# A change to a kernel

A Trainium2 kernel in raw Bass. Each change is traced through the code before it is run; then its result is given, and at the end why.

## The inputs

From the reference program:

~~~python
kernel_name = 'mk_cond_resid_d1_seqx_r2_4bcdfd'
_drawn_inputs = setup_inputs
def setup_inputs(seed: int=0):
    np.random.seed(seed)
    _w = jnp.asarray
    def _rec_inputs():
        import jax
        import jax.numpy as jnp
        _rk = jax.random.key(seed)
        x = 4.136e-05 + 0.9999 * jax.random.normal(jax.random.fold_in(_rk, 1), (32, 512, 512), jnp.float32)
        _lenS = 512 - jax.random.randint(jax.random.fold_in(_rk, 7), (32,), 0, max(1, 512 // 4) + 1, jnp.int32)
        _lenS2 = 512 - jax.random.randint(jax.random.fold_in(_rk, 8), (32,), 0, max(1, 512 // 4) + 1, jnp.int32)
        cond_1024 = -0.00608245 + 1.00131 * jax.random.normal(jax.random.fold_in(_rk, 11), (32, 512), jnp.float32)
        return (x, cond_1024)
    x, cond_1024 = _rec_inputs()
    def _L0_cond_setup():
        import jax, jax.numpy as jnp
        import numpy as np
        B, T, D_IN, V_IN, E = (64, 128, 512, 512, 512)
        key = jax.random.key(seed)
        ks = jax.random.split(key, 16)
        s = 0.01
        return {'video': jax.random.normal(ks[0], (B, V_IN), jnp.float32), 'seq': jax.random.normal(ks[1], (B, T, D_IN), jnp.float32), 'W_z': jax.random.normal(ks[2], (D_IN, E), jnp.float32) * s, 'U_z': jax.random.normal(ks[3], (E, E), jnp.float32) * s, 'C_z': jax.random.normal(ks[4], (V_IN, E), jnp.float32) * s, 'b_z': jnp.zeros((E,), jnp.float32), 'W_r': jax.random.normal(ks[5], (D_IN, E), jnp.float32) * s, 'U_r': jax.random.normal(ks[6], (E, E), jnp.float32) * s, 'C_r': jax.random.normal(ks[7], (V_IN, E), jnp.float32) * s, 'b_r': jnp.zeros((E,), jnp.float32), 'W': jax.random.normal(ks[8], (D_IN, E), jnp.float32) * s, 'U': jax.random.normal(ks[9], (E, E), jnp.float32) * s, 'C': jax.random.normal(ks[10], (V_IN, E), jnp.float32) * s, 'b': jnp.zeros((E,), jnp.float32)}
    _L0_cond_all = _L0_cond_setup()
    _L0_cond_in = {k: v for k, v in _L0_cond_all.items() if k in ('W_z', 'U_z', 'C_z', 'b_z', 'W_r', 'U_r', 'C_r', 'b_r', 'W', 'U', 'C', 'b')}
    del _L0_cond_all
    return {'x': x, 'cond_1024': cond_1024, 'L0_cond_W_z': _L0_cond_in['W_z'], 'L0_cond_U_z': _L0_cond_in['U_z'], 'L0_cond_C_z': _L0_cond_in['C_z'], 'L0_cond_b_z': _L0_cond_in['b_z'], 'L0_cond_W_r': _L0_cond_in['W_r'], 'L0_cond_U_r': _L0_cond_in['U_r'], 'L0_cond_C_r': _L0_cond_in['C_r'], 'L0_cond_b_r': _L0_cond_in['b_r'], 'L0_cond_W': _L0_cond_in['W'], 'L0_cond_U': _L0_cond_in['U'], 'L0_cond_C': _L0_cond_in['C'], 'L0_cond_b': _L0_cond_in['b']}
def setup_inputs(seed=0):
    import zlib
    import numpy as np
    out = dict(_drawn_inputs(seed))
    spreads = {'L0_cond_b_z': (0.0, 0.8), 'L0_cond_b_r': (0.0, 0.8), 'L0_cond_b': (0.0, 0.1)}
    factors = {'L0_cond_W_z': 3.823,
     'L0_cond_U_z': 8.0,
     'L0_cond_C_z': 4.656,
     'L0_cond_W_r': 8.0,
     'L0_cond_U_r': 8.0,
     'L0_cond_C_r': 8.0}
    for name, (base, spread) in spreads.items():
        noise = np.random.default_rng([zlib.crc32(name.encode()), seed]).standard_normal(out[name].shape)
        drawn = base * np.exp(spread * noise) if base else spread * noise
        out[name] = jnp.asarray(drawn.astype(out[name].dtype))
    for name, factor in factors.items():
        out[name] = (out[name] * factor).astype(out[name].dtype)
    return out
~~~

## The kernel

This version passes the check below.

~~~python
import concourse.bass as bass
from concourse import mybir
from contextlib import ExitStack
def conditioned_gru_residual_kernel(nc, x, cond, W_z, U_z, C_z, b_z, W_r, U_r, C_r, b_r, W_h, U_h, C_h, b_h, out):
    f32, f16, bf16, i32 = mybir.dt.float32, mybir.dt.float16, mybir.dt.bfloat16, mybir.dt.int32
    ALU, ACT, AX = mybir.AluOpType, mybir.ActivationFunctionType, mybir.AxisListType
    B, T, D = x.shape
    E = U_z.shape[1]
    P = 128
    J = P // B
    Q = P // B
    N = E // J
    G = 3
    R, Z, C = 0, 1, 2
    BANK = 512
    SET = 4
    BLOCK = 8
    BODY = 8
    BUFS = 4
    OUTS = 2
    STEPS = BLOCK * BODY
    PASSES = T // STEPS
    SLOTS = 4
    HALVES = 2
    PARTS = ((0, 0), (0, 1), (1, 0))
    GROUPS = Q * len(PARTS)
    BEFORE_C = 3
    OUT_BEFORE_X = 2
    ROUND = 32
    POW = 14
    LEAST = 2.0 ** -60
    SETS = T // SET
    TOTAL_STEP, POWER_STEP, DOWN_STEP = 0, 1, 2
    SUM_STEP, WHOLE_STEP, HIGH_STEP, TURN_AHEAD = 0, 1, 2, 3
    UZ, UR = G, G + 1
    SPLITS = (R, Z, C, UZ, UR)
    GATES = 2
    W_GATES, W_C, U_GATES = 0, 1, 2
    SCALES = ((R, Z), (C,), (UZ, UR))
    SCALE_OF = {g: k for k, group in enumerate(SCALES) for g in group}
    assert D == E and J * N == E and Q * B == N and T % STEPS == 0
    x_rows = x.rearrange("b (n t) (j e) -> n j b t e", t=BLOCK, j=J)
    out_rows = out.rearrange("b (n t) (j e) -> n j b t e", t=BLOCK, j=J)
    ctx = ExitStack()
    with ctx:
        def sb(name, shape, dt=f32):
            return ctx.enter_context(nc.sbuf_tensor(name, shape, dt))
        def sem(name):
            return ctx.enter_context(nc.semaphore(name))
        u = sb("u", [P, G, Q, E])
        w_stage = sb("w_stage", [P, G, Q, E])
        w = [sb(n, [P, G, Q, E], f16) for n in ("w_hi", "w_lo")]
        uz = [sb(n, [P, Q, E], f16) for n in ("uz_hi", "uz_lo")]
        ur = [sb(n, [P, Q, E], f16) for n in ("ur_hi", "ur_lo")]
        h_hi, h_lo = sb("h_hi", [P, N], f16), sb("h_lo", [P, N], f16)
        gates_up, gates_down, gates_minus = sb("gates_up", [P, 1]), sb("gates_down", [P, 1]), sb("gates_minus", [P, 1])
        c_w = sb("c_w", [P, G, Q, E])
        x_nat = [sb(f"x_nat{n}", [P, BLOCK, N]) for n in range(BUFS)]
        result = [sb(f"result{n}", [P, BLOCK, N]) for n in range(OUTS)]
        x_abs = sb("x_abs", [P, SET * N], bf16)
        x_sum = sb("x_sum", [P, 3])
        x_pow, x_up, x_down = ([sb(f"{n}{k}", [P, c]) for k in range(2)] for n, c in (("x_pow", 1), ("x_up", 1), ("x_down", 2)))
        x_whole = [sb(f"x_whole{k}", [P, SET * N]) for k in range(2)]
        table = sb("table", [P, 1])
        x_parts = [sb(f"x_parts{k}", [P, SET * N, 2], f16) for k in range(2)]
        x_t = sb("x_t", [P, SET, N, 2], f16)
        row_sum, all_sum = sb("row_sum", [P, B]), sb("all_sum", [P, B])
        w_top = sb("w_top", [P, len(SPLITS)])
        w_pow, w_up, w_down = (sb(n, [P, len(SCALES)]) for n in ("w_pow", "w_up", "w_down"))
        state = sb("state", [P, SLOTS, N])
        h_t = sb("h_t", [P, N])
        reset = sb("reset", [P, N])
        reset_t = sb("reset_t", [P, N])
        gate_r, gate_z, gate_c = sb("gate_r", [P, N]), sb("gate_z", [P, N]), sb("gate_c", [P, N])
        keep, kept, taken = sb("keep", [P, N]), sb("kept", [P, N]), sb("taken", [P, N])
        cond_nat = sb("cond_nat", [P, N])
        cond_t = sb("cond_t", [P, N])
        bias = sb("bias", [P, G, N])
        base = sb("base", [P, G, N])
        zeros = sb("zeros", [P, BANK], f16)
        banks = [ctx.enter_context(nc.psum_tensor(f"banks{k}", [P, GATES, BANK], f32)) for k in range(2)]
        c_bank = ctx.enter_context(nc.psum_tensor("c_bank", [P, HALVES, BANK], f32))
        p_bank = [ctx.enter_context(nc.psum_tensor(f"p_bank{k}", [P, BANK], f32)) for k in range(2)]
        def cell(k, g):
            return banks[k][:, g, 0:N]
        s_state_zero, s_zeros = sem("s_state_zero"), sem("s_zeros")
        s_cond_in, s_bias_in = sem("s_cond_in"), sem("s_bias_in")
        s_c_in, s_w_in, s_u_in = ([sem(f"{n}{g}") for g in range(G)] for n in ("s_c_in", "s_w_in", "s_u_in"))
        s_cond_t, s_base_mm, s_base, s_bits = sem("s_cond_t"), sem("s_base_mm"), sem("s_base"), sem("s_bits")
        x_in = [sem(f"x_in{n}") for n in range(BUFS)]
        result_out = [sem(f"result_out{n}") for n in range(OUTS)]
        s_row_sum, s_all_sum = sem("s_row_sum"), sem("s_all_sum")
        s_w_top, s_w_total, s_w_link, s_w_up, s_w_hi, s_w_lo = (
            sem(n) for n in ("s_w_top", "s_w_total", "s_w_link", "s_w_up", "s_w_hi", "s_w_lo"))
        h_hi_ready, h_lo_ready, s_gates_scale = sem("h_hi_ready"), sem("h_lo_ready"), sem("s_gates_scale")
        x_whole_ready, x_down_ready = sem("x_whole_ready"), sem("x_down_ready")
        x_summed, x_totaled, x_link, x_scaled = sem("x_summed"), sem("x_totaled"), sem("x_link"), sem("x_scaled")
        x_hi_ready, x_lo_ready, x_t_ready = sem("x_hi_ready"), sem("x_lo_ready"), sem("x_t_ready")
        seeded, c_seeded, projected = sem("seeded"), sem("c_seeded"), sem("projected")
        r_mm, z_mm, c_mm = sem("r_mm"), sem("z_mm"), sem("c_mm")
        r_gate, z_keep, z_gate, c_gate = sem("r_gate"), sem("z_keep"), sem("z_gate"), sem("c_gate")
        reset_ready, reset_t_ready = sem("reset_ready"), sem("reset_t_ready")
        kept_ready, taken_ready = sem("kept_ready"), sem("taken_ready")
        h_ready, h_t_ready, out_ready = sem("h_ready"), sem("h_t_ready"), sem("out_ready")
        def stage_of(g):
            return u[:, Z] if g == UZ else u[:, R] if g == UR else w_stage[:, g]
        def split_of(g, part_):
            return uz[part_][:] if g == UZ else ur[part_][:] if g == UR else w[part_][:, g]
        def half(a):
            return slice(N // HALVES * a, N // HALVES * (a + 1))
        def base_cell(g):
            return c_bank[:, 0, 0:N] if g == C else cell(1, g)
        def half_cols(j, a):
            return slice(N * j + N // HALVES * a, N * j + N // HALVES * (a + 1))
        def in_halves(tile):
            return tile.rearrange("p (a n) -> p a n", a=HALVES)
        def part(j):
            return slice(B * j, B * (j + 1))
        def cols(c):
            return slice(N * c, N * (c + 1))
        block = ctx.enter_context(nc.Block())
        @block.sync
        def _(sp):
            def load_x(n, j):
                for p in range(J):
                    sp.dma_start(x_nat[j][part(p)], x_rows[n, p]).then_inc(x_in[j], 16)
            def load_weights(tile, source, done):
                rows = source.rearrange("(j q s) e -> j s q e", j=J, q=Q)
                for p in range(J):
                    sp.dma_start(tile[part(p)], rows[p]).then_inc(done, 16)
            load_weights(w_stage[:, R], W_r, s_w_in[R])
            load_x(0, 0)
            load_weights(w_stage[:, Z], W_z, s_w_in[Z])
            load_weights(w_stage[:, C], W_h, s_w_in[C])
            for p in range(J):
                sp.dma_start(cond_nat[part(p)], cond[:, cols(p)]).then_inc(s_cond_in, 16)
            load_weights(u[:, Z], U_z, s_u_in[Z])
            load_weights(u[:, R], U_r, s_u_in[R])
            for g, b in enumerate((b_r, b_z, b_h)):
                for p in range(J):
                    sp.dma_start(bias[part(p), g], b[cols(p)].unsqueeze(0).to_broadcast([B, N])).then_inc(s_bias_in, 16)
            for g, c in enumerate((C_r, C_z, C_h)):
                load_weights(c_w[:, g], c, s_c_in[g])
            load_x(1, 1)
            load_weights(u[:, C], U_h, s_u_in[C])
            sp.wait_ge(out_ready, OUT_BEFORE_X)
            for n in range(2, BUFS):
                load_x(n, n)
            def block_of_steps(i, j, last):
                n = i * BODY + j
                sp.wait_ge(out_ready, BLOCK * (n + 1) if last else sp.snap(BLOCK * n + BLOCK))
                if not (last and j >= BODY - BUFS):
                    load_x(n + BUFS, j % BUFS)
                for p in range(J):
                    sp.dma_start(out_rows[n, p], result[j % OUTS][part(p)]).then_inc(result_out[j % OUTS], 16)
            with nc.Fori(0, PASSES - 1, engines=[sp.engine], hint_back_edge=True) as i:
                for j in range(BODY):
                    block_of_steps(i, j, False)
            for j in range(BODY):
                block_of_steps(PASSES - 1, j, True)
            for n in range(OUTS):
                sp.wait_ge(result_out[n], 16 * J * (T // BLOCK // OUTS))
        @block.gpsimd
        def _(pool):
            nc.gpsimd.memset(state[:], 0.0).then_inc(s_state_zero, 1)
            nc.gpsimd.memset(h_t[:], 0.0).then_inc(s_state_zero, 1)
            nc.gpsimd.memset(zeros[:], 0.0).then_inc(s_zeros, 1)
            nc.gpsimd.memset(all_sum[:], 1.0).then_inc(s_all_sum, 1)
            nc.gpsimd.memset(row_sum[:], 0.0).then_inc(s_row_sum, 1)
            for p in range(J):
                pool.wait_ge(s_row_sum, p + 1)
                nc.gpsimd.affine_select(out=row_sum[:], in_=row_sum[:], compare_op=ALU.not_equal, fill=1.0, base=-B * p,
                                        pattern=[[-1, B]], channel_multiplier=1).then_inc(s_row_sum, 1)
            pool.wait_ge(s_state_zero, 2)
            pool.sem_inc(h_t_ready, HALVES)
            def rest_of_x(k, part_of):
                return nc.gpsimd.tensor_tensor(x_parts[k][:, part_of, 1], x_whole[k][:, part_of], x_parts[k][:, part_of, 0],
                                               ALU.subtract)
            pool.wait_ge(x_hi_ready, 1)
            rest_of_x(0, slice(0, SET * N)).then_inc(x_lo_ready, SET)
            def step(i, tt, first, last):
                s = i * STEPS + tt
                j, t = divmod(tt, BLOCK)
                m, c = tt // SET + 1, tt % SET
                now = s + 1 if first or last else pool.snap(s + 1)
                pool.wait_ge(z_keep, now)
                nc.gpsimd.tensor_tensor(kept[:], keep[:], state[:, (tt - 1) % SLOTS], ALU.mult).then_inc(kept_ready, 1)
                if not (last and m == STEPS // SET):
                    if c == 0:
                        sets = i * (STEPS // SET) + (m + 1)
                        pool.wait_ge(x_hi_ready, sets if first or last else pool.snap(sets))
                    rest_of_x(m % 2, cols(c)).then_inc(x_lo_ready, 1)
                o = j % OUTS
                if t == 0 and (j >= OUTS or not first):
                    pool.wait_ge(result_out[o], 16 * J * (i * (BODY // OUTS) + j // OUTS))
                pool.wait_ge(h_ready, HALVES * (s + 1) if first or last else pool.snap(HALVES * s + HALVES))
                if not (last and tt == STEPS - 1):
                    pool.wait_ge(h_lo_ready, HALVES * (s + 2) if first or last else pool.snap(HALVES * s + 2 * HALVES))
                nc.gpsimd.tensor_tensor(result[o][:, t], x_nat[j % BUFS][:, t], state[:, tt % SLOTS], ALU.add)\
                    .then_inc(out_ready, 1)
            for tt in range(STEPS):
                step(0, tt, True, False)
            with nc.Fori(1, PASSES - 1, engines=[pool.engine], hint_back_edge=True) as i:
                for tt in range(STEPS):
                    step(i, tt, False, False)
            for tt in range(STEPS):
                step(PASSES - 1, tt, False, True)
        @block.tensor
        def _(pe):
            def product(out, turned, weights, first=False, halves=None):
                for q in range(Q):
                    if halves is not None and q % (Q // HALVES) == 0:
                        pe.wait_ge(*halves[q * HALVES // Q])
                    for j in range(J):
                        last = nc.tensor.matmul(out[part(j)], turned[:, part(q)], weights[:, q, cols(j)],
                                                start=first and q == 0, stop=q == Q - 1, skip_group_check=True)
                return last
            def candidate_product(halves):
                for h in range(HALVES):
                    pe.wait_ge(*halves[h])
                    qs = range(Q // HALVES * h, Q // HALVES * (h + 1))
                    order = [(q, a) for a in range(HALVES) for q in qs] if h else [(q, a) for q in qs for a in range(HALVES)]
                    for q, a in order:
                        for j in range(J):
                            last = nc.tensor.matmul(c_bank[part(j), a, 0:N // HALVES], reset_t[:, part(q)],
                                                    u[:, C, q, half_cols(j, a)], start=False, stop=q == Q - 1,
                                                    skip_group_check=True)
                        if q == Q - 1:
                            last.then_inc(c_mm, 1)
            def project(k, c, g0, g1):
                for f in range(g0, g1):
                    q, (a, b) = f // len(PARTS), PARTS[f % len(PARTS)]
                    for j in range(J):
                        last = nc.tensor.matmul(p_bank[k][part(j), 0:G * N], x_t[:, c, part(q), a],
                                                w[b][:, :, q, cols(j)], start=f == 0, stop=f == GROUPS - 1,
                                                skip_group_check=True)
                    if f == GROUPS - 1:
                        last.then_inc(projected, 1)
            def total(out, ones, of):
                for n, column in enumerate(of):
                    for j in range(J):
                        last = nc.tensor.matmul(out[part(j)], ones[:], column, start=n == 0, stop=n == len(of) - 1,
                                                skip_group_check=True)
                return last
            def clear_bits(tile):
                for g in range(2):
                    nc.tensor.matmul(tile[:, g], zeros[:, 0:P], zeros[:], start=True, stop=True).then_inc(s_bits, 1)
            def total_x(k, c, of, sets):
                pe.wait_ge(x_summed, sets)
                total(p_bank[k][:, G * N + c:G * N + c + 1], row_sum, [x_sum[:, of:of + 1]]).then_inc(x_totaled, 1)
            def reset_product(out, halves):
                passes = [(h, a, b) for h in range(HALVES) for a in range(2) for b in range(2 - a)]
                for n, (h, a, b) in enumerate(passes):
                    if b == 0:
                        pe.wait_ge((h_hi_ready, h_lo_ready)[a], halves[h])
                    for q in range(Q // HALVES * h, Q // HALVES * (h + 1)):
                        for j in range(J):
                            last = nc.tensor.matmul(out[part(j)], (h_hi, h_lo)[a][:, part(q)], ur[b][:, q, cols(j)],
                                                    start=False, stop=n == len(passes) - 1 and q == Q - 1,
                                                    skip_group_check=True)
                return last
            def update_product(out):
                for a, b in PARTS:
                    for q in range(Q):
                        for j in range(J):
                            last = nc.tensor.matmul(out[part(j)], (h_hi, h_lo)[a][:, part(q)], uz[b][:, q, cols(j)],
                                                    start=False, stop=q == Q - 1, skip_group_check=True)
                return last
            pe.wait_ge(s_row_sum, J + 1)
            for m in range(2):
                total_x(1, m, 1 + m, m + 1)
            pe.wait_ge(s_all_sum, 1)
            tops = 0
            for k, group in enumerate(SCALES):
                tops += len(group)
                pe.wait_ge(s_w_top, tops)
                total(banks[0][:, Z, k:k + 1], all_sum, [w_top[:, g:g + 1] for g in group]).then_inc(s_w_total, 1)
                pe.wait_ge(s_w_up, k + 1)
            pe.wait_ge(s_w_hi, G)
            pe.wait_ge(s_w_lo, G)
            for s in range(2):
                pe.wait_ge(x_t_ready, s + 1)
                project(s, s, 0, GROUPS)
            pe.wait_ge(s_zeros, 1)
            clear_bits(banks[0])
            pe.wait_ge(s_cond_t, 1)
            for g in range(G):
                pe.wait_ge(s_c_in[g], 16 * J)
                product(base_cell(g), cond_t, c_w[:, g], first=True).then_inc(s_base_mm, 1)
            pe.wait_ge(s_base, G)
            clear_bits(c_bank)
            clear_bits(banks[1])
            pe.wait_ge(seeded, 1)
            pe.wait_ge(c_seeded, 1)
            pe.sem_inc(r_mm, 1)
            pe.sem_inc(z_mm, 1)
            pe.sem_inc(c_mm, HALVES)
            pe.wait_ge(x_t_ready, 3)
            project(0, 2, 0, GROUPS)
            total_x(TOTAL_STEP % 2, 0, 0, 3)
            pe.wait_ge(s_w_hi, len(SPLITS))
            pe.wait_ge(s_w_lo, len(SPLITS))
            pe.wait_ge(s_u_in[C], 16 * J)
            def step(m, tt):
                s = m * SET + tt
                c, k = tt % SET, tt % 2
                now = pe.snap(s + 1)
                halves = [pe.snap(HALVES * s + (a + 1)) for a in range(HALVES)]
                pe.wait_ge(seeded, now)
                reset_product(cell(k, R), halves).then_inc(r_mm, 1)
                update_product(cell(k, Z)).then_inc(z_mm, 1)
                pe.wait_ge(c_seeded, now)
                if c == TOTAL_STEP:
                    total_x(TOTAL_STEP % 2, 0, 0, pe.snap(m + (tt // SET + 3)))
                pe.wait_ge(x_t_ready, pe.snap(s + 3))
                project(k, (c + 2) % SET, 0, BEFORE_C)
                candidate_product([(reset_t_ready, a) for a in halves])
                project(k, (c + 2) % SET, BEFORE_C, GROUPS)
            with pe.Fori(0, SETS) as m:
                for tt in range(1, SET + 1):
                    step(m, tt)
        @block.scalar
        def _(act):
            def set_of(m):
                return x_nat[m // 2 % BUFS][:, m % 2 * SET:(m % 2 + 1) * SET]
            def sum_x(m, c):
                nc.scalar.activation(x_abs[:], set_of(m), ACT.Abs, accum_out=x_sum[:, c:c + 1]).then_inc(x_summed, 1)
            def whole_x(m):
                nc.scalar.activation(x_whole[m % 2][:], set_of(m), ACT.Copy, scale=x_up[m % 2][:]).then_inc(x_whole_ready, 1)
            def high_x(m):
                nc.scalar.activation(x_parts[m % 2][:, :, 0], set_of(m), ACT.Copy, scale=x_up[m % 2][:])\
                    .then_inc(x_hi_ready, 1)
            act.wait_ge(x_in[0], 16 * J)
            sum_x(0, 1)
            act.wait_ge(x_summed, 1)
            sum_x(1, 2)
            act.wait_ge(x_scaled, 1)
            whole_x(0)
            high_x(0)
            act.wait_ge(x_scaled, 2)
            whole_x(1)
            high_x(1)
            for g in SPLITS:
                k = SCALE_OF[g]
                act.wait_ge(s_w_up, k + 1)
                nc.scalar.activation(split_of(g, 0), stage_of(g), ACT.Copy, scale=w_up[:, k:k + 1]).then_inc(s_w_hi, 1)
            nc.scalar.activation(table[:], w_up[:, 0:1], ACT.Sigmoid)
            act.wait_ge(s_gates_scale, 1)
            def step(i, tt, last, first=False):
                s = i * STEPS + tt
                k = tt % 2
                now = s + 1 if first or last else act.snap(s + 1)
                for a in range(HALVES):
                    act.wait_ge(h_t_ready, HALVES * s + (a + 1) if first or last else act.snap(HALVES * s + (a + 1)))
                    nc.scalar.activation(h_hi[:, half(a)], h_t[:, half(a)], ACT.Copy, scale=2.0 ** POW)\
                        .then_inc(h_hi_ready, 1)
                act.wait_ge(r_mm, now)
                for a in range(HALVES):
                    nc.scalar.activation(gate_r[:, half(a)], banks[k][:, R, half(a)], ACT.Sigmoid, scale=gates_down[:])\
                        .then_inc(r_gate, 1)
                act.wait_ge(z_mm, now)
                nc.scalar.activation(keep[:], cell(k, Z), ACT.Sigmoid, scale=gates_minus[:]).then_inc(z_keep, 1)
                nc.scalar.activation(gate_z[:], cell(k, Z), ACT.Sigmoid, scale=gates_down[:]).then_inc(z_gate, 1)
                for a in range(HALVES):
                    act.wait_ge(c_mm, HALVES * s + (a + 1) if first or last else act.snap(HALVES * s + (a + 1)))
                    nc.scalar.activation(gate_c[:, half(a)], c_bank[:, a, 0:N // HALVES], ACT.Tanh).then_inc(c_gate, 1)
                def count(v):
                    return v if first or last else act.snap(v)
                def more(sets):
                    return not (last and tt // SET + sets >= STEPS // SET)
                m, t = divmod(tt, SET)
                now_m = i * (STEPS // SET) + m
                if first and tt == 0:
                    act.wait_ge(x_in[1], 16 * J)
                    act.wait_ge(x_summed, 2)
                    sum_x(2, 0)
                if t == SUM_STEP and not more(3):
                    act.sem_inc(x_summed, 1)
                if t == SUM_STEP and more(3):
                    act.wait_ge(x_totaled, count(now_m + 3))
                    if (m + 3) % 2 == 0:
                        b, u_ = divmod((m + 3) // 2, BUFS)
                        act.wait_ge(x_in[u_], count(16 * J * (i * (BODY // BUFS) + b + 1)))
                    sum_x(m + 3, 0)
                if t == WHOLE_STEP and more(2):
                    act.wait_ge(x_scaled, count(now_m + 3))
                    act.wait_ge(x_lo_ready, count(SET * now_m + SET))
                    whole_x(m + 2)
                if t == HIGH_STEP and more(2):
                    act.wait_ge(x_t_ready, count(SET * now_m + SET))
                    high_x(m + 2)
            for tt in range(SET):
                step(0, tt, False, True)
            with nc.Fori(0, PASSES - 1, engines=[act.engine], hint_back_edge=True) as i:
                nc.scalar.activation(table[:], gates_minus[:], ACT.Sigmoid)
                for tt in range(SET, STEPS + SET):
                    step(i, tt, False)
            for tt in range(SET, STEPS):
                step(PASSES - 1, tt, True)
            act.sem_inc(h_hi_ready, HALVES)
        @block.vector
        def _(dve):
            V = nc.vector
            links = [0]
            def link(op):
                op.then_inc(s_w_link, 1)
                links[0] += 1
                dve.wait_ge(s_w_link, links[0])
            def up_of(out, power, pow_=POW):
                return V.tensor_scalar(out.bitcast(i32), power.bitcast(i32), -1.0, float((254 + pow_) << 23),
                                       ALU.mult, ALU.add)
            def exponent_of(out, power):
                return V.tensor_scalar(out.bitcast(i32), power.bitcast(i32), 0x7F800000, None, ALU.bitwise_and)
            def power_x(k, total, m, count):
                dve.wait_ge(x_totaled, count(m + 1))
                exponent_of(x_pow[k][:], total).then_inc(x_link, 1)
            def least_x(k, m, count):
                dve.wait_ge(x_link, count(2 * m + 1))
                V.tensor_scalar(x_pow[k][:], x_pow[k][:], LEAST, None, ALU.max).then_inc(x_link, 1)
            def up_x(k, m, count):
                dve.wait_ge(x_link, count(2 * m + 2))
                up_of(x_up[k][:], x_pow[k][:]).then_inc(x_scaled, 1)
            def scale_down(k):
                V.tensor_scalar(x_down[k][:], w_down[:, 0:2], x_pow[k][:], None, ALU.mult).then_inc(x_down_ready, 1)
            def turn_x(k, c, sets):
                dve.wait_ge(x_lo_ready, sets)
                V.transpose(x_t[:, c].rearrange("p n a -> p (n a)").bitcast(i32),
                            x_parts[k][:, cols(c)].rearrange("p n a -> p (n a)").bitcast(i32)).then_inc(x_t_ready, 1)
            def seed_gates(k, d):
                V.scalar_tensor_tensor(banks[k][:, :, 0:N], p_bank[k][:, 0:GATES * N].rearrange("p (g n) -> p g n", g=GATES),
                                       x_down[d][:, W_GATES:W_GATES + 1], base[:, 0:GATES], ALU.mult, ALU.add)\
                    .then_inc(seeded, 1)
            def seed_c(k, d):
                V.scalar_tensor_tensor(c_bank[:, :, 0:N // HALVES], in_halves(p_bank[k][:, cols(C)]),
                                       x_down[d][:, W_C:W_C + 1], in_halves(base[:, C]), ALU.mult, ALU.add)\
                    .then_inc(c_seeded, 1)
            def top_of_w(g):
                dve.wait_ge((s_u_in[Z] if g == UZ else s_u_in[R] if g == UR else s_w_in[g]), 16 * J)
                V.tensor_reduce(w_top[:, g:g + 1], stage_of(g), AX.XY, ALU.max, apply_absolute_value=True)\
                    .then_inc(s_w_top, 1)
            def scale_of_w(k):
                dve.wait_ge(s_w_total, k + 1)
                power = w_pow[:, k:k + 1]
                link(V.tensor_copy(power, banks[0][:, Z, k:k + 1]))
                link(exponent_of(power, power))
                link(V.tensor_scalar(power, power, LEAST, None, ALU.max))
                up_of(w_up[:, k:k + 1], power).then_inc(s_w_up, 1)
                link(V.tensor_scalar(w_down[:, k:k + 1], power, 2.0 ** (-2 * POW), None, ALU.mult))
            def rest_of_w(m):
                g = SPLITS[m]
                k = SCALE_OF[g]
                dve.wait_ge(s_w_hi, m + 1)
                flat = [t.rearrange("p q e -> p (q e)") for t in (split_of(g, 1), stage_of(g), split_of(g, 0))]
                V.scalar_tensor_tensor(flat[0], flat[1], w_up[:, k:k + 1], flat[2], ALU.mult, ALU.subtract)\
                    .then_inc(s_w_lo, 1)
            def scales_of_gates():
                link(V.tensor_copy(gates_down[:], w_down[:, U_GATES:U_GATES + 1]))
                link(V.tensor_scalar(gates_minus[:], gates_down[:], -1.0, None, ALU.mult))
                link(up_of(gates_up[:], w_pow[:, U_GATES:U_GATES + 1], 2 * POW))
                link(V.tensor_scalar(base[:, 0:GATES], base[:, 0:GATES], gates_up[:], None, ALU.mult))
                link(V.tensor_scalar(w_down[:, W_GATES:W_GATES + 1], w_down[:, W_GATES:W_GATES + 1], gates_up[:], None,
                                     ALU.mult))
                dve.sem_inc(s_gates_scale, 1)
            top_of_w(R)
            dve.wait_ge(x_totaled, 2)
            for m in range(2):
                power_x(m, p_bank[1][:, G * N + m:G * N + m + 1], m, int)
                least_x(m, m, int)
                up_x(m, m, int)
            for c in range(TURN_AHEAD):
                turn_x(0, c, SET)
            top_of_w(Z)
            scale_of_w(W_GATES)
            top_of_w(C)
            scale_of_w(W_C)
            dve.wait_ge(s_cond_in, 16 * J)
            V.transpose(cond_t[:], cond_nat[:]).then_inc(s_cond_t, 1)
            rest_of_w(0)
            rest_of_w(1)
            top_of_w(UZ)
            rest_of_w(2)
            top_of_w(UR)
            scale_of_w(U_GATES)
            rest_of_w(3)
            rest_of_w(4)
            def base_of(g):
                dve.wait_ge(s_base_mm, g + 1)
                V.tensor_tensor(base[:, g], base_cell(g), bias[:, g], ALU.add).then_inc(s_base, 1)
            dve.wait_ge(s_bias_in, 16 * J * G)
            base_of(R)
            base_of(Z)
            dve.wait_ge(s_base, C)
            scales_of_gates()
            scale_down(0)
            base_of(C)
            dve.wait_ge(s_base, G)
            dve.wait_ge(x_down_ready, 1)
            dve.wait_ge(projected, 1)
            seed_gates(0, 0)
            dve.wait_ge(s_bits, 6)
            def step(i, tt, last):
                s = i * ROUND + tt
                m, t = divmod(tt, SET)
                now_m = i * (ROUND // SET) + m
                old, new = state[:, (tt - 1) % SLOTS], state[:, tt % SLOTS]
                def count(v):
                    return v if last else dve.snap(v)
                now = count(s + 1)
                def more(sets):
                    return not (last and m + sets >= ROUND // SET)
                for a in range(HALVES):
                    dve.wait_ge(h_hi_ready, count(HALVES * s + (a + 1)))
                    V.scalar_tensor_tensor(h_lo[:, half(a)], h_t[:, half(a)], 2.0 ** POW, h_hi[:, half(a)], ALU.mult,
                                           ALU.subtract).then_inc(h_lo_ready, 1)
                seed_c(tt % 2, m % 2)
                if t == POWER_STEP and more(2):
                    dve.wait_ge(projected, count(s + 2))
                    power_x(m % 2, p_bank[TOTAL_STEP % 2][:, G * N:G * N + 1], now_m + 2, count)
                if t == DOWN_STEP and more(1):
                    scale_down((m + 1) % 2)
                for a in range(HALVES):
                    ready = count(HALVES * s + (a + 1))
                    dve.wait_ge(r_gate, ready)
                    V.tensor_tensor(reset[:, half(a)], gate_r[:, half(a)], old[:, half(a)], ALU.mult).then_inc(reset_ready, 1)
                    dve.wait_ge(reset_ready, ready)
                    V.transpose(reset_t[:, half(a)], reset[:, half(a)]).then_inc(reset_t_ready, 1)
                if t == POWER_STEP and more(2):
                    least_x(m % 2, now_m + 2, count)
                if not (last and tt == ROUND - 1):
                    if t == SET - 1:
                        dve.wait_ge(x_down_ready, count(now_m + 2))
                    dve.wait_ge(projected, count(s + 2))
                    seed_gates((tt + 1) % 2, (tt + 1) // SET % 2)
                if t == POWER_STEP and more(2):
                    up_x(m % 2, now_m + 2, count)
                dve.wait_ge(kept_ready, now)
                if last and tt >= ROUND - TURN_AHEAD:
                    dve.sem_inc(x_t_ready, 1)
                else:
                    ahead_m, c = divmod(tt + TURN_AHEAD, SET)
                    turn_x(ahead_m % 2, c, count(s + (TURN_AHEAD + 1)))
                ready = [count(HALVES * s + (a + 1)) for a in range(HALVES)]
                def take(a):
                    dve.wait_ge(c_gate, ready[a])
                    V.tensor_tensor(taken[:, half(a)], gate_c[:, half(a)], gate_z[:, half(a)], ALU.mult).then_inc(taken_ready, 1)
                def renew(a):
                    dve.wait_ge(taken_ready, ready[a])
                    V.tensor_tensor(new[:, half(a)], taken[:, half(a)], kept[:, half(a)], ALU.add).then_inc(h_ready, 1)
                def turn(a):
                    dve.wait_ge(h_ready, ready[a])
                    V.transpose(h_t[:, half(a)], new[:, half(a)]).then_inc(h_t_ready, 1)
                take(0)
                renew(0)
                take(1)
                turn(0)
                renew(1)
                turn(1)
            with nc.Fori(0, T // ROUND - 1, engines=[dve.engine], hint_back_edge=True) as i:
                for tt in range(ROUND):
                    step(i, tt, False)
            for tt in range(ROUND):
                step(T // ROUND - 1, tt, True)
            dve.sem_inc(seeded, 1)
            dve.sem_inc(c_seeded, 1)
            dve.sem_inc(h_lo_ready, HALVES)
            dve.sem_inc(reset_t_ready, HALVES)
_INS = ["x", "cond_1024", "L0_cond_W_z", "L0_cond_U_z", "L0_cond_C_z", "L0_cond_b_z", "L0_cond_W_r", "L0_cond_U_r",
        "L0_cond_C_r", "L0_cond_b_r", "L0_cond_W", "L0_cond_U", "L0_cond_C", "L0_cond_b"]
def kernel(**inputs):
    import numpy as _np
    import concourse.bacc as _bacc
    from concourse import mybir as _mybir
    from concourse.bass_utils import run_bass_kernel_spmd as _run
    nc = _bacc.Bacc("TRN2", target_bir_lowering=False, num_devices=1)
    arrays, args = {}, []
    for name in _INS:
        a = _np.ascontiguousarray(inputs[name])
        arrays[f"in_{name}_dram"] = a
        args.append(nc.dram_tensor(f"in_{name}_dram", a.shape, _mybir.dt.from_np(a.dtype), kind="ExternalInput").ap())
    shape = inputs["x"].shape
    args.append(nc.dram_tensor("out_dram", shape, _mybir.dt.float32, kind="ExternalOutput").ap())
    conditioned_gru_residual_kernel(nc, *args)
    r = _run(nc, [arrays], core_ids=[0])
    return r.results[0]["out_dram"]
~~~

## The check

Each version is built for the chip and then run in the instruction-level simulator with its race detector on. The run must end, and the outputs must be finite and agree with the reference within bounds. A version can fail by a data race, a semaphore race, a deadlock, NaN or inf, wrong values, a read of memory that it has not written, or a refusal by the build. The simulator fills memory that was never written with NaN and refuses most reads of bytes that still belong to an earlier tile.

## Change 1, to the kernel above

~~~diff
--- before.py
+++ after.py
@@ -25,15 +25,14 @@
     PARTS = ((0, 0), (0, 1), (1, 0))
     GROUPS = Q * len(PARTS)
     BEFORE_C = 3
-    OUT_BEFORE_X = 2
-    ROUND = 32
+    PE_SLOT, DVE_SLOT = 0, 8
     POW = 14
     LEAST = 2.0 ** -60
     SETS = T // SET
     TOTAL_STEP, POWER_STEP, DOWN_STEP = 0, 1, 2
     SUM_STEP, WHOLE_STEP, HIGH_STEP, TURN_AHEAD = 0, 1, 2, 3
     UZ, UR = G, G + 1
-    SPLITS = (R, Z, C, UZ, UR)
+    SPLITS = (R, Z, C, UR, UZ)
     GATES = 2
     W_GATES, W_C, U_GATES = 0, 1, 2
     SCALES = ((R, Z), (C,), (UZ, UR))
@@ -125,29 +124,33 @@
                 for p in range(J):
                     sp.dma_start(x_nat[j][part(p)], x_rows[n, p]).then_inc(x_in[j], 16)
             def load_weights(tile, source, done):
-                rows = source.rearrange("(j q s) e -> j s q e", j=J, q=Q)
-                for p in range(J):
-                    sp.dma_start(tile[part(p)], rows[p]).then_inc(done, 16)
+                rows = source.rearrange("(j q s) e -> q j s e", j=J, q=Q)
+                for q in range(Q):
+                    sp.dma_start(tile[:, q], rows[q]).then_inc(done, 16)
             load_weights(w_stage[:, R], W_r, s_w_in[R])
+            load_weights(w_stage[:, Z], W_z, s_w_in[Z])
             load_x(0, 0)
-            load_weights(w_stage[:, Z], W_z, s_w_in[Z])
             load_weights(w_stage[:, C], W_h, s_w_in[C])
-            for p in range(J):
-                sp.dma_start(cond_nat[part(p)], cond[:, cols(p)]).then_inc(s_cond_in, 16)
+            sp.dma_start(cond_nat[:], cond.rearrange("b (j e) -> j b e", j=J)).then_inc(s_cond_in, 16)
             load_weights(u[:, Z], U_z, s_u_in[Z])
             load_weights(u[:, R], U_r, s_u_in[R])
             for g, b in enumerate((b_r, b_z, b_h)):
-                for p in range(J):
-                    sp.dma_start(bias[part(p), g], b[cols(p)].unsqueeze(0).to_broadcast([B, N])).then_inc(s_bias_in, 16)
+                sp.dma_start(bias[:, g], b.rearrange("(j e) -> j e", j=J).unsqueeze(1).to_broadcast([J, B, N])).then_inc(s_bias_in, 16)
             for g, c in enumerate((C_r, C_z, C_h)):
                 load_weights(c_w[:, g], c, s_c_in[g])
-            load_x(1, 1)
             load_weights(u[:, C], U_h, s_u_in[C])
-            sp.wait_ge(out_ready, OUT_BEFORE_X)
-            for n in range(2, BUFS):
+            for n in range(1, BUFS):
                 load_x(n, n)
             def block_of_steps(i, j, last):
                 n = i * BODY + j
+                if last and j == BODY - 1:
+                    sp.wait_ge(out_ready, T - 1)
+                    for p in range(J):
+                        sp.dma_start(out_rows[n, p][:, 0:BLOCK - 1], result[j % OUTS][part(p), 0:BLOCK - 1])\
+                            .then_inc(result_out[j % OUTS], 16)
+                    sp.wait_ge(out_ready, T)
+                    sp.dma_start(out_rows[n][:, :, BLOCK - 1], result[j % OUTS][:, BLOCK - 1]).then_inc(result_out[j % OUTS], 16)
+                    return
                 sp.wait_ge(out_ready, BLOCK * (n + 1) if last else sp.snap(BLOCK * n + BLOCK))
                 if not (last and j >= BODY - BUFS):
                     load_x(n + BUFS, j % BUFS)
@@ -159,7 +162,7 @@
             for j in range(BODY):
                 block_of_steps(PASSES - 1, j, True)
             for n in range(OUTS):
-                sp.wait_ge(result_out[n], 16 * J * (T // BLOCK // OUTS))
+                sp.wait_ge(result_out[n], 16 * J * (T // BLOCK // OUTS) + (16 if n == OUTS - 1 else 0))
         @block.gpsimd
         def _(pool):
             nc.gpsimd.memset(state[:], 0.0).then_inc(s_state_zero, 1)
@@ -242,9 +245,8 @@
                         last = nc.tensor.matmul(out[part(j)], ones[:], column, start=n == 0, stop=n == len(of) - 1,
                                                 skip_group_check=True)
                 return last
-            def clear_bits(tile):
-                for g in range(2):
-                    nc.tensor.matmul(tile[:, g], zeros[:, 0:P], zeros[:], start=True, stop=True).then_inc(s_bits, 1)
+            def clear_bits(cells):
+                nc.tensor.matmul(cells, zeros[:, 0:P], zeros[:, 0:N], start=True, stop=True).then_inc(s_bits, 1)
             def total_x(k, c, of, sets):
                 pe.wait_ge(x_summed, sets)
                 total(p_bank[k][:, G * N + c:G * N + c + 1], row_sum, [x_sum[:, of:of + 1]]).then_inc(x_totaled, 1)
@@ -266,41 +268,43 @@
                             last = nc.tensor.matmul(out[part(j)], (h_hi, h_lo)[a][:, part(q)], uz[b][:, q, cols(j)],
                                                     start=False, stop=q == Q - 1, skip_group_check=True)
                 return last
+            def total_w(k):
+                pe.wait_ge(s_w_top, sum(len(group) for group in SCALES[:k + 1]))
+                total(banks[0][:, Z, k:k + 1], all_sum, [w_top[:, g:g + 1] for g in SCALES[k]]).then_inc(s_w_total, 1)
+            pe.wait_ge(s_all_sum, 1)
+            total_w(W_GATES)
+            pe.wait_ge(s_w_up, W_GATES + 1)
+            total_w(W_C)
             pe.wait_ge(s_row_sum, J + 1)
             for m in range(2):
                 total_x(1, m, 1 + m, m + 1)
-            pe.wait_ge(s_all_sum, 1)
-            tops = 0
-            for k, group in enumerate(SCALES):
-                tops += len(group)
-                pe.wait_ge(s_w_top, tops)
-                total(banks[0][:, Z, k:k + 1], all_sum, [w_top[:, g:g + 1] for g in group]).then_inc(s_w_total, 1)
-                pe.wait_ge(s_w_up, k + 1)
+            pe.wait_ge(s_w_up, W_C + 1)
+            total_w(U_GATES)
+            pe.wait_ge(s_cond_t, 1)
+            for g in range(G):
+                pe.wait_ge(s_c_in[g], 16 * Q)
+                product(base_cell(g), cond_t, c_w[:, g], first=True).then_inc(s_base_mm, 1)
+            pe.wait_ge(s_w_up, U_GATES + 1)
+            pe.wait_ge(s_zeros, 1)
+            for g in range(GATES):
+                clear_bits(cell(0, g))
+            clear_bits(c_bank[:, 1, 0:N])
             pe.wait_ge(s_w_hi, G)
             pe.wait_ge(s_w_lo, G)
             for s in range(2):
                 pe.wait_ge(x_t_ready, s + 1)
                 project(s, s, 0, GROUPS)
-            pe.wait_ge(s_zeros, 1)
-            clear_bits(banks[0])
-            pe.wait_ge(s_cond_t, 1)
-            for g in range(G):
-                pe.wait_ge(s_c_in[g], 16 * J)
-                product(base_cell(g), cond_t, c_w[:, g], first=True).then_inc(s_base_mm, 1)
-            pe.wait_ge(s_base, G)
-            clear_bits(c_bank)
-            clear_bits(banks[1])
             pe.wait_ge(seeded, 1)
-            pe.wait_ge(c_seeded, 1)
             pe.sem_inc(r_mm, 1)
             pe.sem_inc(z_mm, 1)
+            pe.wait_ge(c_seeded, 1)
             pe.sem_inc(c_mm, HALVES)
             pe.wait_ge(x_t_ready, 3)
+            total_x(TOTAL_STEP % 2, 0, 0, 3)
             project(0, 2, 0, GROUPS)
-            total_x(TOTAL_STEP % 2, 0, 0, 3)
             pe.wait_ge(s_w_hi, len(SPLITS))
             pe.wait_ge(s_w_lo, len(SPLITS))
-            pe.wait_ge(s_u_in[C], 16 * J)
+            pe.wait_ge(s_u_in[C], 16 * Q)
             def step(m, tt):
                 s = m * SET + tt
                 c, k = tt % SET, tt % 2
@@ -316,7 +320,7 @@
                 project(k, (c + 2) % SET, 0, BEFORE_C)
                 candidate_product([(reset_t_ready, a) for a in halves])
                 project(k, (c + 2) % SET, BEFORE_C, GROUPS)
-            with pe.Fori(0, SETS) as m:
+            with nc.Fori(0, SETS, engines=[pe.engine], hint_back_edge=True, head_slot={pe.engine: PE_SLOT}) as m:
                 for tt in range(1, SET + 1):
                     step(m, tt)
         @block.scalar
@@ -334,16 +338,19 @@
             sum_x(0, 1)
             act.wait_ge(x_summed, 1)
             sum_x(1, 2)
-            act.wait_ge(x_scaled, 1)
-            whole_x(0)
-            high_x(0)
-            act.wait_ge(x_scaled, 2)
-            whole_x(1)
-            high_x(1)
-            for g in SPLITS:
+            def high_w(g):
                 k = SCALE_OF[g]
                 act.wait_ge(s_w_up, k + 1)
                 nc.scalar.activation(split_of(g, 0), stage_of(g), ACT.Copy, scale=w_up[:, k:k + 1]).then_inc(s_w_hi, 1)
+            high_w(R)
+            high_w(Z)
+            for m in range(2):
+                act.wait_ge(x_scaled, m + 1)
+                whole_x(m)
+                high_x(m)
+            high_w(C)
+            high_w(UR)
+            high_w(UZ)
             nc.scalar.activation(table[:], w_up[:, 0:1], ACT.Sigmoid)
             act.wait_ge(s_gates_scale, 1)
             def step(i, tt, last, first=False):
@@ -361,6 +368,8 @@
                 act.wait_ge(z_mm, now)
                 nc.scalar.activation(keep[:], cell(k, Z), ACT.Sigmoid, scale=gates_minus[:]).then_inc(z_keep, 1)
                 nc.scalar.activation(gate_z[:], cell(k, Z), ACT.Sigmoid, scale=gates_down[:]).then_inc(z_gate, 1)
+                if last and tt == STEPS - 1:
+                    act.sem_inc(h_hi_ready, HALVES)
                 for a in range(HALVES):
                     act.wait_ge(c_mm, HALVES * s + (a + 1) if first or last else act.snap(HALVES * s + (a + 1)))
                     nc.scalar.activation(gate_c[:, half(a)], c_bank[:, a, 0:N // HALVES], ACT.Tanh).then_inc(c_gate, 1)
@@ -397,7 +406,6 @@
                     step(i, tt, False)
             for tt in range(SET, STEPS):
                 step(PASSES - 1, tt, True)
-            act.sem_inc(h_hi_ready, HALVES)
         @block.vector
         def _(dve):
             V = nc.vector
@@ -456,58 +464,56 @@
             def scales_of_gates():
                 link(V.tensor_copy(gates_down[:], w_down[:, U_GATES:U_GATES + 1]))
                 link(V.tensor_scalar(gates_minus[:], gates_down[:], -1.0, None, ALU.mult))
+                dve.sem_inc(s_gates_scale, 1)
                 link(up_of(gates_up[:], w_pow[:, U_GATES:U_GATES + 1], 2 * POW))
-                link(V.tensor_scalar(base[:, 0:GATES], base[:, 0:GATES], gates_up[:], None, ALU.mult))
                 link(V.tensor_scalar(w_down[:, W_GATES:W_GATES + 1], w_down[:, W_GATES:W_GATES + 1], gates_up[:], None,
                                      ALU.mult))
-                dve.sem_inc(s_gates_scale, 1)
+                dve.wait_ge(s_bias_in, 16 * G)
+                link(V.tensor_scalar(bias[:, 0:GATES], bias[:, 0:GATES], gates_up[:], None, ALU.mult))
+            def bases():
+                dve.wait_ge(s_base_mm, GATES)
+                V.scalar_tensor_tensor(base[:, 0:GATES], banks[1][:, :, 0:N], gates_up[:], bias[:, 0:GATES], ALU.mult, ALU.add)\
+                    .then_inc(s_base, 1)
+                dve.wait_ge(s_base_mm, G)
+                V.tensor_tensor(base[:, C], base_cell(C), bias[:, C], ALU.add).then_inc(s_base, 1)
             top_of_w(R)
+            top_of_w(Z)
+            scale_of_w(W_GATES)
+            top_of_w(C)
+            dve.wait_ge(s_cond_in, 16)
+            V.transpose(cond_t[:], cond_nat[:]).then_inc(s_cond_t, 1)
+            scale_of_w(W_C)
             dve.wait_ge(x_totaled, 2)
             for m in range(2):
                 power_x(m, p_bank[1][:, G * N + m:G * N + m + 1], m, int)
                 least_x(m, m, int)
                 up_x(m, m, int)
+            top_of_w(UZ)
+            top_of_w(UR)
+            rest_of_w(0)
+            scale_of_w(U_GATES)
+            rest_of_w(1)
             for c in range(TURN_AHEAD):
                 turn_x(0, c, SET)
-            top_of_w(Z)
-            scale_of_w(W_GATES)
-            top_of_w(C)
-            scale_of_w(W_C)
-            dve.wait_ge(s_cond_in, 16 * J)
-            V.transpose(cond_t[:], cond_nat[:]).then_inc(s_cond_t, 1)
-            rest_of_w(0)
-            rest_of_w(1)
-            top_of_w(UZ)
             rest_of_w(2)
-            top_of_w(UR)
-            scale_of_w(U_GATES)
-            rest_of_w(3)
-            rest_of_w(4)
-            def base_of(g):
-                dve.wait_ge(s_base_mm, g + 1)
-                V.tensor_tensor(base[:, g], base_cell(g), bias[:, g], ALU.add).then_inc(s_base, 1)
-            dve.wait_ge(s_bias_in, 16 * J * G)
-            base_of(R)
-            base_of(Z)
-            dve.wait_ge(s_base, C)
             scales_of_gates()
             scale_down(0)
-            base_of(C)
-            dve.wait_ge(s_base, G)
+            bases()
+            rest_of_w(3)
+            dve.wait_ge(s_base, 2)
             dve.wait_ge(x_down_ready, 1)
             dve.wait_ge(projected, 1)
             seed_gates(0, 0)
-            dve.wait_ge(s_bits, 6)
-            def step(i, tt, last):
-                s = i * ROUND + tt
+            dve.wait_ge(s_bits, GATES + 1)
+            def begin(i, tt, last):
+                s = i * STEPS + tt
                 m, t = divmod(tt, SET)
-                now_m = i * (ROUND // SET) + m
-                old, new = state[:, (tt - 1) % SLOTS], state[:, tt % SLOTS]
+                now_m = i * (STEPS // SET) + m
                 def count(v):
                     return v if last else dve.snap(v)
                 now = count(s + 1)
                 def more(sets):
-                    return not (last and m + sets >= ROUND // SET)
+                    return not (last and m + sets >= STEPS // SET)
                 for a in range(HALVES):
                     dve.wait_ge(h_hi_ready, count(HALVES * s + (a + 1)))
                     V.scalar_tensor_tensor(h_lo[:, half(a)], h_t[:, half(a)], 2.0 ** POW, h_hi[:, half(a)], ALU.mult,
@@ -518,6 +524,16 @@
                     power_x(m % 2, p_bank[TOTAL_STEP % 2][:, G * N:G * N + 1], now_m + 2, count)
                 if t == DOWN_STEP and more(1):
                     scale_down((m + 1) % 2)
+            def go_on(i, tt, last):
+                s = i * STEPS + tt
+                m, t = divmod(tt, SET)
+                now_m = i * (STEPS // SET) + m
+                old, new = state[:, (tt - 1) % SLOTS], state[:, tt % SLOTS]
+                def count(v):
+                    return v if last else dve.snap(v)
+                now = count(s + 1)
+                def more(sets):
+                    return not (last and m + sets >= STEPS // SET)
                 for a in range(HALVES):
                     ready = count(HALVES * s + (a + 1))
                     dve.wait_ge(r_gate, ready)
@@ -526,7 +542,7 @@
                     V.transpose(reset_t[:, half(a)], reset[:, half(a)]).then_inc(reset_t_ready, 1)
                 if t == POWER_STEP and more(2):
                     least_x(m % 2, now_m + 2, count)
-                if not (last and tt == ROUND - 1):
+                if not (last and tt == STEPS - 1):
                     if t == SET - 1:
                         dve.wait_ge(x_down_ready, count(now_m + 2))
                     dve.wait_ge(projected, count(s + 2))
@@ -534,11 +550,16 @@
                 if t == POWER_STEP and more(2):
                     up_x(m % 2, now_m + 2, count)
                 dve.wait_ge(kept_ready, now)
-                if last and tt >= ROUND - TURN_AHEAD:
+                if last and tt >= STEPS - TURN_AHEAD:
                     dve.sem_inc(x_t_ready, 1)
                 else:
                     ahead_m, c = divmod(tt + TURN_AHEAD, SET)
                     turn_x(ahead_m % 2, c, count(s + (TURN_AHEAD + 1)))
+                if last and tt == STEPS - 1:
+                    dve.sem_inc(seeded, 1)
+                    dve.sem_inc(c_seeded, 1)
+                    dve.sem_inc(h_lo_ready, HALVES)
+                    dve.sem_inc(reset_t_ready, HALVES)
                 ready = [count(HALVES * s + (a + 1)) for a in range(HALVES)]
                 def take(a):
                     dve.wait_ge(c_gate, ready[a])
@@ -555,15 +576,16 @@
                 turn(0)
                 renew(1)
                 turn(1)
-            with nc.Fori(0, T // ROUND - 1, engines=[dve.engine], hint_back_edge=True) as i:
-                for tt in range(ROUND):
-                    step(i, tt, False)
-            for tt in range(ROUND):
-                step(T // ROUND - 1, tt, True)
-            dve.sem_inc(seeded, 1)
-            dve.sem_inc(c_seeded, 1)
-            dve.sem_inc(h_lo_ready, HALVES)
-            dve.sem_inc(reset_t_ready, HALVES)
+            begin(0, 0, True)
+            rest_of_w(4)
+            with nc.Fori(0, PASSES - 1, engines=[dve.engine], hint_back_edge=True, head_slot={dve.engine: DVE_SLOT}) as i:
+                for tt in range(STEPS):
+                    go_on(i, tt, False)
+                    begin(i, tt + 1, False)
+            for tt in range(STEPS):
+                go_on(PASSES - 1, tt, True)
+                if tt < STEPS - 1:
+                    begin(PASSES - 1, tt + 1, True)
 _INS = ["x", "cond_1024", "L0_cond_W_z", "L0_cond_U_z", "L0_cond_C_z", "L0_cond_b_z", "L0_cond_W_r", "L0_cond_U_r",
         "L0_cond_C_r", "L0_cond_b_r", "L0_cond_W", "L0_cond_U", "L0_cond_C", "L0_cond_b"]
 def kernel(**inputs):
~~~

### Trace

1. Hunks in order.
   - Constants: `OUT_BEFORE_X` and `ROUND` go, `PE_SLOT, DVE_SLOT` come, and `SPLITS` ends `UR, UZ`.
   - Sync: weights are loaded per q. `cond`, each bias and the last output row become single DMAs. x blocks 1 to 3 load with no wait. The last block is stored in two pieces (`result_out`).
   - PE: `clear_bits` takes cells, `s_bits` ends at 3, `total_w` is new, and the prologue is reordered over `banks`, `c_bank` and `p_bank`. The loop gains hints.
   - ACT: `high_w` is interleaved with x, and the closing `h_hi_ready` increment moves before the last Tanh.
   - DVE: the prologue is reordered, `bases` is new, and `step` is split into `begin`/`go_on` over 64 steps. The closing increments of `seeded`, `c_seeded`, `h_lo_ready` and `reset_t_ready` move before `take`.

2. Shapes: B=32, P=128, J=Q=4, N=128, G=3. `"(j q s) e -> q j s e"` puts row (j,q,s) on partition 32j+s in column block q, as before. Four DMAs give 64, and both `16 * J` and `16 * Q` are 64. `s_cond_in` reaches 16 and `s_bias_in` reaches 48 = `16 * G`. Each wait is for the full count, so the partial-completion warning for DMA semaphores does not bite. Whether the builder balances [4,32,128] against [128,128] is not shown in the printed lines.

3. Output tail: T=512, so there are 64 blocks, 32 per result buffer. Block 63 has j=7 and uses buffer 1. It posts 4+1 DMAs, and the final wait adds 16 for n=1. The first piece covers rows 0 to 6 at `out_ready` 511, while Pool writes only row 7. The second piece waits for 512. The bytes are disjoint. Blocks 1 to 3 of x go to `x_nat[1..3]`, untouched before.

4. Could the prologue deadlock?
   - DVE does tops R and Z, then waits `s_w_total` 1. PE needs `s_w_top` 2, so it proceeds.
   - `s_w_up` 1 releases PE to `total_w(W_C)` at `s_w_top` 3, and ACT to `high_w(R)` after its sums.
   - DVE needs `x_totaled` 2, which PE gives after `x_summed` 2.
   - `total_w(U_GATES)` needs `s_w_top` 5. DVE posts UZ and UR before `rest_of_w(0)`.
   - `rest_of_w(2)` needs `s_w_hi` 3, and ACT gives C after `x_scaled` 2.
   - PE's projections need `s_w_lo` 3, posted before `bases`. `bases` needs `s_base_mm` 3, which precedes them on PE.
   - `rest_of_w(3)` is UR, the fourth `high_w`; `rest_of_w(4)` is UZ, the fifth.
   - `total_x(...,3)` needs ACT's `sum_x(2, 0)` at the end of step 0. That needs only r_mm 1, z_mm 1 and c_mm 2, all posted earlier.

   The chain ends.

5. PSUM in the prologue. DVE reads `banks[0][:, Z, k]`, and each next PE write to that bank waits `s_w_up`, which follows the linked copy. The base products write `banks[1]` and `c_bank` bank 0 with start, setting bits on columns 0:128 in all four quadrants. `clear_bits` covers `banks[0]` and `c_bank` bank 1. So every later `start=False` cell has its bits set, and the seeds accumulate. Does `seed_gates(0, 0)` race the clear? It waits `projected` 1, whose matmul is after the clears on PE; matmuls complete in program order, as the Trainium skill's TensorE page states.

6. Arithmetic of `bases`: product*gates_up + bias*gates_up equals the old (product+bias)*gates_up. `gates_up` and the scaled `bias` are both linked before use, and only one input is in PSUM. `scale_down(0)` follows the linked `w_down` update. The early `s_gates_scale` covers `gates_down` and `gates_minus`, both linked.

7. `total_x` before `project(0, 2)`: the project's start clears bits, not column 384's data. DVE reads the column only after `projected` 3 and `x_totaled` 3. Values hold.

8. DVE loop: trip i runs `go_on(i, 0..63)` and `begin(i, 1..64)`. `begin(i, 64)` has s=64i+64, m=16, parity 0 and t=0, the same as `begin(i+1, 0)`. The last pass stops at `begin(7, 63)`. Counts agree with s.

9. The tail on PE. `Fori(0, SETS)` has m=0..127 and tt=1..4, so s runs 1 to 512, while real steps end at 511. Step 512 is a dummy with k=0, and its `candidate_product` writes `c_bank` both halves. The last Tanh, at s=511, reads `c_bank[:, a, 0:N // HALVES]` after c_mm 1023 and 1024. What holds the dummy write behind that read?
   - `seeded` 513 and `c_seeded` 513: DVE now posts them before `take(0)`, so before `wait_ge(c_gate, ...)` for step 511.
   - `h_hi_ready` 1025 and 1026: `act.sem_inc(h_hi_ready, HALVES)` now sits before the Tanh loop.
   - `h_lo_ready` 1026: posted by the same DVE group.
   - `x_t_ready` 515: its last increment is also before `take`.
   - `x_summed` 131: posted at step 508.
   - `reset_t_ready` 1025 and 1026: same early group.

   None follows the Tanh of step 511. In the old code the DVE increments came after `take`, which waited `c_gate`, so the order existed. Here a PE write and an ACT read of the same bank and quadrants have no order. About a hundred matmuls lie between, but that is elapsed time, not a semaphore.

10. Are the dummy's other writes harmful? Step 511 uses `banks[1]`, and the dummy writes `banks[0]`, whose gate reads ended at step 510. `h_hi`, `h_lo` and `reset_t` are not rewritten. The hazard is confined to `c_bank`.

11. `reset_t_ready` at the end: the transposes of step 511 take it to 1023 and 1024, then `dve.sem_inc(reset_t_ready, HALVES)` adds 2. Between them stands only the `kept_ready` wait, met through `z_keep`, plus other sem_incs. A sequencer increment waits for dispatch, not completion, by the PSUM page of the Trainium skill. From 1022, the +2 could meet PE's wait for 1023 while a transpose is in flight. `seeded`, `h_lo_ready` and `c_seeded` are safe: the r_gate and `reset_ready` waits show their earlier writers finished.

12. Weighing. Two faults lie in the moved closing increments. The missing order between the last Tanh and the dummy candidate write holds on every schedule. The `reset_t_ready` overtaking depends on how the increment is timed against the engine, so it ranks second. Nothing in the prologue or loop split shows a fault. The forecast is a data race on `c_bank`, with a semaphore race on `reset_t_ready` as the alternative.

Verdict before the run: it fails with a data race (chance of passing: 23 in 100).

### Result

The version failed with a semaphore race.

~~~text
SemaphoreRace: DVE (I-10913) increments semaphore 154:reset_t_ready from 1024 to 1026 and is not ordered after PE (I-3111)'s wait for it >= 1024, which can be met by DVE (I-10907) (incremented it to 1024) and also by this update: on hardware the wait may pass after either.
~~~

## Trying a fix

Step 11 found it: DVE's increment of `reset_t_ready` to 1026 is unordered against PE's wait for 1024. Step 9's `c_bank` hazard hangs on the same line. Posting after `take(1)` follows `c_gate` 1024, hence PE's wait and both Tanh reads; waiting on `reset_t_ready` alone would leave step 9.

~~~diff
--- before.py
+++ after.py
@@ -560,5 +560,4 @@
                     dve.sem_inc(c_seeded, 1)
                     dve.sem_inc(h_lo_ready, HALVES)
-                    dve.sem_inc(reset_t_ready, HALVES)
                 ready = [count(HALVES * s + (a + 1)) for a in range(HALVES)]
                 def take(a):
@@ -574,4 +573,6 @@
                 renew(0)
                 take(1)
+                if last and tt == STEPS - 1:
+                    dve.sem_inc(reset_t_ready, HALVES)
                 turn(0)
                 renew(1)
~~~

The chain PE wait 1024, `c_mm` 1024, Tanh, `c_gate` 1024, DVE increment now orders the update, and it holds the dummy `candidate_product` behind both reads of `c_bank`. The total stays 1026, and `c_gate` 1024 needs only counts up to 1024, so no cycle arises. The remaining risk is a fault that the early stop hid, in the other early increments or the split last store; their counts and bytes check out. Chance of passing: 86 in 100.

The patched version passed the check.

The run confirms that the chain through `c_gate` cures the semaphore race, and the check reports no race on `c_bank`; the version was not run on a chip. One increment moves, giving up the dummy candidate product's early start; the dummy's earlier products may still overlap the last Tanh. The forecast's "`c_gate` 1024 needs only counts up to 1024" holds for `reset_t_ready`; on the way Pool also waits for `result_out[1]` at 1984, which earlier stores alone supply.

## Why change 1 failed

An increment that a wait did not count is safe when ordered after that wait or after the increments that it counted; here it was ordered after neither. Before the change, DVE's closing increments ran after the whole last step, whose `take(1)` supplied the order. On a chip harm is possible: the increment could let PE read stale `reset_t`. Whether the timing permits it: not run.

The trace in hindsight. Step 11 had the fault but named the wrong wait: the `reset_ready` 1024 wait stands behind the first transpose, so the wait in doubt is the one for 1024, not 1023. Step 12 ranked it second as timing-dependent, yet the checker needs only missing order. The order of events would have settled it: the dummy step writes `c_bank` only after PE has passed its wait for `reset_t_ready` 1025, which needs DVE's increment to 1026, so the semaphore fault is met first. Step 9's "About a hundred matmuls" is low: 148 stand between the two candidate products. Step 4's "needs only" leaves out `h_t_ready` and `x_in[1]`, which Pool and the loads post without waiting for PE.

Step 9's hazard is real in the printed code of change 1: none of the moved increments follows the last Tanh. In the patched version `reset_t_ready` does. The other early increments stay, harmless to `c_bank`, because they release only the dummy's earlier products, and its candidate product waits for `reset_t_ready` 1025.

To carry over. When a closing semaphore increment is moved earlier, check that it is still ordered, directly or through other engines, after each consumer's last real wait on that semaphore, or after the increments which that wait counts; if two unordered increments can meet one wait, rank that before any memory hazard lying behind both the wait and the later of the two increments.
